# A change to a kernel

A Trainium2 kernel in raw Bass. Each change is traced through the code before it is run; then its result is given, and at the end why.

## The inputs

From the reference program:

~~~python
kernel_name = 'mk_dlrm_tower_d1_rec_r8_e531a7'
~~~

The reference program's inputs, by name, type and shape:

~~~text
dense_ctx: float32 [512, 16]
ids: int32 [512, 39]
tbl_0: float32 [1250, 16]
tbl_1: float32 [12500, 16]
tbl_2: float32 [1250, 16]
tbl_3: float32 [1000, 16]
tbl_4: float32 [125000, 16]
tbl_5: float32 [1000, 16]
tbl_6: float32 [12500, 16]
tbl_7: float32 [12500, 16]
tbl_8: float32 [1000, 16]
tbl_9: float32 [1250, 16]
tbl_10: float32 [12500, 16]
tbl_11: float32 [1250, 16]
tbl_12: float32 [1000, 16]
tbl_13: float32 [1250, 16]
tbl_14: float32 [1000, 16]
tbl_15: float32 [1000, 16]
tbl_16: float32 [12500, 16]
tbl_17: float32 [1250, 16]
tbl_18: float32 [12500, 16]
tbl_19: float32 [1250, 16]
tbl_20: float32 [125000, 16]
tbl_21: float32 [1000, 16]
tbl_22: float32 [1000, 16]
tbl_23: float32 [12500, 16]
tbl_24: float32 [1000, 16]
tbl_25: float32 [1250, 16]
tbl_26: float32 [1250, 16]
tbl_27: float32 [1250, 16]
tbl_28: float32 [12500, 16]
tbl_29: float32 [12500, 16]
tbl_30: float32 [12500, 16]
tbl_31: float32 [125000, 16]
tbl_32: float32 [12500, 16]
tbl_33: float32 [12500, 16]
tbl_34: float32 [12500, 16]
tbl_35: float32 [125000, 16]
tbl_36: float32 [1000, 16]
tbl_37: float32 [125000, 16]
tbl_38: float32 [12500, 16]
W_top1: float32 [400, 512]
b_top1: float32 [512]
W_top2: float32 [512, 256]
b_top2: float32 [256]
W_top3: float32 [256, 1]
L0_rec_f0: float32 [1521, 128]
L0_rec_f1: float32 [4992, 128]
L0_rec_f2: float32 [4992, 128]
~~~

## The kernel

This version passes the check below.

~~~python
from contextlib import ExitStack
import numpy as np
import concourse.bass as bass
from concourse import mybir
F32 = mybir.dt.float32
F32R = mybir.dt.float32r
I32 = mybir.dt.int32
ALU = mybir.AluOpType
ACT = mybir.ActivationFunctionType
AX_X = mybir.AxisListType.X
B = 512
F = 39
D = 16
M = 128
P = 128
FEATURES = 3 * M + 16
H1, H2 = 512, 256
COLS = 512
BLK = 8
GROUPS = B // P
TPG = 4
TILES = GROUPS * TPG
NBLK = COLS // P
LO = 64
KX = LO + F
FG = 10
ROT = 4
C0 = 7
FS = F + 1
SEL_REP = 0
SEL_A = FG
SEL_B = FG + 1
NSEL = FG + 1 + C0
SEL_COLS = NSEL * P + FS
UNITS = FG + 2
SPLIT = 3
WHOLE0 = 3
ITEMS = FG + 1 + C0
AHEAD = 4
def items_of(step):
    cross = [("L1", g) for g in range(FG)]
    if step.place == TILES - 1:
        return cross
    if step.place < 0:
        return [None] * FG + [("A", 0)] + [("B", c) for c in range(C0)]
    first = L0_AT[step.q]
    return cross[:first] + [("A", 0)] + [("B", c) for c in range(C0)] + cross[first:]
def unit_of(step, k):
    items = items_of(step)
    kind, n = items[k]
    if kind == "B":
        at = items.index(("A", 0))
        return at + (0 if n <= WHOLE0 else 1)
    at = items.index(("A", 0)) if ("A", 0) in items else len(items)
    return k if k < at else k - ITEMS + UNITS
def splits_at(item):
    return item is not None and (item[0] == "L1" or item in (("B", 2), ("B", C0 - 1)))
def contracts_at(item):
    return item is not None and (item[0] == "L1" or item in (("B", WHOLE0), ("B", C0 - 1)))
class Step:
    def __init__(self, value, place, group):
        self.value, self.place, self.group = value, place, group
    @property
    def q(self):
        return self.place % TPG
    def back(self, n=1):
        return Step(self.value - n, self.place - n, None)
def units_through(step, u):
    return step.value * UNITS + (2 + u + 1)
def reps_through(step, k):
    return step.value * ITEMS + (1 + C0 + k + 1)
def products_through(step, k, part=1):
    count = {"L1": 2, "A": 0, "B": 1}
    names = items_of(step)[:k + 1]
    here = sum(count[it[0]] for it in names if it is not None)
    if names[-1] is not None and names[-1][0] == "L1" and part == 0:
        here -= 1
    if step.place < 0:
        return here
    return step.value * (2 * FG + C0) + (C0 + here)
def fields_before(q, u):
    order = (3, 0, 1, 2)
    return sum(sum(GATHER_AT[x]) for x in order[:order.index(q)]) + sum(GATHER_AT[q][:u])
def ring(u):
    return u % 3
def bank(k):
    return (1 + C0 + k) % 3
S_AT_LAST = (1, 2, 3, 4, 5)
L0_AT = (4, 4, 4, 4)
S_AT = {0: (1, 3, 4, 5, 6), 1: (1, 3, 5, 7, 9), 2: (1, 3, 5, 7, 9), 3: (1, 3, 5, 7, 9)}
L2_AT = (8, 10, 12)
TOP_AT = (14, 16, 17)
PREP_AT = (13, 13, 14, 15)
X0D_AT = (13, 14)
L2_CUT = (0, 13, 26, F)
DIAG_AT = {0: 13, 1: 13, 2: 13, 3: 13}
LAG = 2
X1_LAG = 1
WARM = (12, 9, 34)
GATHER_AT = {
    3: (0, 0, 1, 0, 2, 1, 1, 1, 1, 1, 1, 0),
    0: (1, 1, 1, 1, 2, 2, 1, 2, 2, 2, 2, 1),
    1: (0, 1, 1, 0, 1, 1, 1, 1, 0, 1, 1, 0),
    2: (0, 1, 0, 1, 1, 1, 0, 0, 0, 0, 0, 0),
}
LAST_GATHER = 2 * TPG - 2
def cross_network(nc, ids, tables, w0a, w0b, w1, w1_w, w2, wt1, bt1, wt2, bt2, wt3, dense_t, selectors, identity, mask8, out):
    with ExitStack() as ctx:
        def sb(name, shape, dt=F32):
            return ctx.enter_context(nc.sbuf_tensor(name, shape, dt))
        def ps(name, shape):
            return ctx.enter_context(nc.psum_tensor(name, shape, F32))
        def sem(name):
            return ctx.enter_context(nc.semaphore(name))
        w1_hi = sb("w1_hi", [P, FG * SPLIT, M], F32R)
        w1_lo = sb("w1_lo", [P, FG * SPLIT, M], F32R)
        w1_whole = sb("w1_whole", [P, FG, M])
        w0_hi = sb("w0_hi", [P, C0, M], F32R)
        w0_lo = sb("w0_lo", [P, C0, M], F32R)
        w0_whole = sb("w0_whole", [P, M])
        w2_sb = sb("w2_sb", [P, F, M])
        wt1_sb = sb("wt1_sb", [P, 4, H1])
        wt2_sb = sb("wt2_sb", [P, H1 // P, H2])
        wt3_sb = sb("wt3_sb", [P, H2 // P])
        bt1_sb = sb("bt1_sb", [P, H1 // P])
        bt2_sb = sb("bt2_sb", [P, H2 // P])
        sel = sb("sel", [KX, SEL_COLS], F32R)
        ident = sb("ident", [P, P])
        mask_sb = sb("mask_sb", [P, BLK])
        tick = sb("tick", [1, 1])
        ids_now = sb("ids_now", [P, F], I32)
        emb = sb("emb", [P, F, D])
        x0_cols = sb("x0_cols", [KX, TPG * COLS], F32R)
        x0_last = sb("x0_last", [KX, COLS], F32R)
        x0_three = sb("x0_three", [P, COLS])
        x0_rows = sb("x0_rows", [P, TPG * NBLK, FS])
        z = sb("z", [P, 2, SPLIT, COLS])
        z_whole = sb("z_whole", [P, 3, COLS])
        z_hi = sb("z_hi", [P, 3, SPLIT, COLS], F32R)
        z_lo = sb("z_lo", [P, 3, SPLIT, COLS], F32R)
        x1_rot = sb("x1_rot", [P, 2, ROT, COLS])
        x2_sb = sb("x2_sb", [P, COLS])
        x2_rows = sb("x2_rows", [P, NBLK, P])
        diag = sb("diag", [P, NBLK, BLK, FS])
        s_sb = sb("s_sb", [P, FS, P])
        r0_tile = sb("r0_tile", [P, 2, NBLK * BLK])
        r0_sb = sb("r0_sb", [P, P])
        r2_sb = sb("r2_sb", [P, P])
        dense_sb = sb("dense_sb", [16, P])
        h1_sb = x2_rows
        h2_sb = sb("h2_sb", [P, H2 // P, P])
        y_sb = sb("y_sb", [1, P])
        w1_raw = s_sb[:, 0:FG * SPLIT, :]
        zf = z[:, :, :, :].rearrange("p a b n -> p (a b n)")
        w0a_raw = x1_rot[:, 0, :, :].rearrange("p a n -> p (a n)")[:, 0:C0 * M].rearrange("p (c m) -> p c m", c=C0)
        w0b_raw = x1_rot[:, 0, :, :].rearrange("p a n -> p (a n)")[:, C0 * M:2 * C0 * M].rearrange("p (c m) -> p c m", c=C0)
        w0_raw = x1_rot[:, 1, :, :].rearrange("p a n -> p (a n)")[:, 0:C0 * M].rearrange("p (c m) -> p c m", c=C0)
        sel_raw = zf[0:KX, 0:SEL_COLS]
        rep = [ps(f"rep{i}", [P, COLS]) for i in range(3)]
        acc0 = ps("acc0", [P, COLS])
        acc1 = [ps(f"acc1_{i}", [P, COLS]) for i in range(2)]
        side = [ps("side_t", [P, COLS]), ps("side_s", [P, COLS])]
        ids_in = sem("ids_in")
        weights_in = sem("weights_in")
        w1_in = sem("w1_in")
        nearly = sem("nearly")
        top_in = sem("top_in")
        dense_in = sem("dense_in")
        blank = sem("blank")
        w0_sum = sem("w0_sum")
        w_hi_done = sem("w_hi_done")
        w_lo_done = sem("w_lo_done")
        gathered = sem("gathered")
        prep_t = sem("prep_t")
        cols_hi = sem("cols_hi")
        cols_lo = sem("cols_lo")
        rows_t = sem("rows_t")
        rows_in = sem("rows_in")
        last_in = sem("last_in")
        rep_ready = sem("rep_ready")
        three_in = sem("three_in")
        prod = sem("prod")
        hi_two = sem("hi_two")
        hi_third = sem("hi_third")
        lo_pool = sem("lo_pool")
        lo_dve = sem("lo_dve")
        unit_done = sem("unit_done")
        x1_in = sem("x1_in")
        x1_turned = sem("x1_turned")
        r0_done = sem("r0_done")
        r0_in = sem("r0_in")
        x2_in = sem("x2_in")
        x2_t = sem("x2_t")
        x2_rows_in = sem("x2_rows_in")
        diag_in = sem("diag_in")
        s_ready = sem("s_ready")
        s_in = sem("s_in")
        r2_ready = sem("r2_ready")
        r2_in = sem("r2_in")
        h1_ready = sem("h1_ready")
        h1_in = sem("h1_in")
        h2_ready = sem("h2_ready")
        h2_in = sem("h2_in")
        y_ready = sem("y_ready")
        y_in = sem("y_in")
        y_out = sem("y_out")
        def prep_bank(g, dq):
            first = isinstance(g, int) and g == 0
            return (side + acc1)[dq] if first else side[dq % 2]
        def turn_quadrants(eng, b, r):
            cut = P - 32 * r
            eng.dma_start(x1_rot[0:cut, b, r, :], x1_rot[32 * r:P, b, 0, :]).then_inc(x1_turned, 16)
            eng.dma_start(x1_rot[cut:P, b, r, :], x1_rot[0:32 * r, b, 0, :]).then_inc(x1_turned, 16)
        block = ctx.enter_context(nc.Block())
        def run_steps(eng, step_of):
            for n in range(TPG - 1):
                step_of(Step(n, n, 0))
            with eng.Fori(0, GROUPS - 2) as g:
                for n in range(TPG - 1, 2 * TPG - 1):
                    step_of(Step(g * TPG + n, n, g + n // TPG))
            for n in range(TILES - TPG - 1, TILES):
                step_of(Step(n, n, n // TPG))
        def wait_low(eng, step, u):
            eng.wait_ge(lo_pool, units_through(step, u))
            eng.wait_ge(lo_dve, units_through(step, u))
        @block.sync
        def _(sp):
            def turn_x1(value, b, rotations=range(1, ROT)):
                sp.wait_ge(x1_in, value + 1)
                for r in rotations:
                    turn_quadrants(sp, b, r)
            def store_y(g):
                sp.wait_ge(y_in, g + 1)
                sp.dma_start(out[bass.ds(g * P, P), :].rearrange("b o -> o b"), y_sb[:, :]).then_inc(y_out, 16)
            def load_dense(g):
                sp.dma_start(dense_sb[:, :], dense_t[:, bass.ds(g * P, P)]).then_inc(dense_in, 16)
            def load_ids(g):
                sp.dma_start(ids_now[:, :], ids[bass.ds(g * P, P), :]).then_inc(ids_in, 16)
            load_ids(0)
            sp.dma_start(sel_raw, selectors[0:KX, :]).then_inc(weights_in, 16)
            sp.dma_start(w0a_raw, w0a).then_inc(weights_in, 16)
            sp.dma_start(w0b_raw, w0b).then_inc(weights_in, 16)
            sp.dma_start(ident[:, :], identity).then_inc(weights_in, 16)
            sp.dma_start(mask_sb[:, :], mask8).then_inc(weights_in, 16)
            sp.dma_start(w1_raw, w1).then_inc(w1_in, 16)
            sp.dma_start(w1_whole[:, :, :], w1_w).then_inc(top_in, 16)
            sp.dma_start(w2_sb[:, :, :], w2).then_inc(top_in, 16)
            sp.dma_start(wt1_sb[:, 0:3, :], wt1[0:3 * P, :].rearrange("(c p) n -> p c n", p=P)).then_inc(top_in, 16)
            sp.dma_start(wt1_sb[0:16, 3, :], wt1[3 * P:FEATURES, :]).then_inc(top_in, 16)
            sp.dma_start(wt2_sb[:, :, :], wt2.rearrange("(c p) n -> p c n", p=P)).then_inc(top_in, 16)
            sp.dma_start(wt3_sb[:, :], wt3).then_inc(top_in, 16)
            sp.dma_start(bt1_sb[:, :], bt1).then_inc(top_in, 16)
            sp.dma_start(bt2_sb[:, :], bt2).then_inc(top_in, 16)
            load_dense(0)
            sp.wait_ge(gathered, 16 * F)
            load_ids(1)
            turn_x1(0, 0, (3, 2))
            def one_step(step):
                if step.q == 3 and step.place <= LAST_GATHER:
                    sp.wait_ge(gathered, step.group * (16 * F) + 32 * F)
                    load_ids(step.group + 2)
                if step.place < TILES - 1:
                    turn_x1(step.value + 1, (step.place + 1) % 2)
                if step.q == 0 and step.place > 0:
                    store_y(step.group - 1)
                    sp.wait_ge(y_out, step.group * 16)
                    load_dense(step.group)
            run_steps(sp, one_step)
            store_y(GROUPS - 1)
            sp.wait_ge(y_out, 16 * GROUPS)
        @block.gpsimd
        def _(pool):
            def gather(f):
                pool.indirect_dma_start(
                    out=emb[:, f, :], out_offset=None, in_=tables[f][:, :],
                    in_offset=bass.IndirectOffsetOnAxis(ap=ids_now[:, f:f + 1], axis=0),
                ).then_inc(gathered, 16)
            def low_part(step, u):
                pool.wait_ge(hi_two, units_through(step, u))
                if step.place >= 0 and not (step.place == 0 and u == 0):
                    pool.wait_ge(unit_done, units_through(step, u - 3))
                pool.tensor_tensor(z_lo[:, ring(u), 0:2, :], z[:, u % 2, 0:2, :], z_hi[:, ring(u), 0:2, :].bitcast(F32),
                                   ALU.subtract).then_inc(lo_pool, 1)
            def one_step(step):
                counts = GATHER_AT[step.q] if step.place <= LAST_GATHER else [0] * UNITS
                for u in range(FG if step.place == TILES - 1 else UNITS):
                    if counts[u] and step.q == 3 and not any(counts[:u]):
                        pool.wait_ge(prep_t, step.group * 4 + 8)
                        pool.wait_ge(ids_in, step.group * 16 + 48)
                    low_part(step, u)
                    for f in range(fields_before(step.q, u), fields_before(step.q, u + 1)):
                        if counts[u]:
                            gather(f)
            pool.wait_ge(ids_in, 16)
            for f in range(F):
                if f == F - 5:
                    pool.memset(tick[:, :], 0.0).then_inc(nearly, 1)
                gather(f)
            before = Step(-1, -1, -1)
            for u in range(FG, UNITS):
                low_part(before, u)
            pool.wait_ge(prep_t, 4)
            pool.wait_ge(ids_in, 32)
            for f in range(sum(GATHER_AT[3])):
                gather(f)
            run_steps(pool, one_step)
        def block_view(ap):
            return ap.rearrange("p (k d b) -> p d k b", d=D, b=BLK)
        @block.scalar
        def _(act):
            def copy(dst, src):
                return act.activation(dst, src, ACT.Copy)
            def columns_hi(g, dq):
                act.wait_ge(prep_t, g * 4 + (dq + 1))
                copy(block_view(x0_cols[0:F, :])[:, 4 * dq:4 * dq + 4],
                     prep_bank(g, dq)[0:F, :].rearrange("p (d k b) -> p d k b", d=4, b=BLK)).then_inc(cols_hi, 1)
            def rows(g, i):
                act.wait_ge(rows_t, g * 2 + (i + 1))
                copy(x0_rows[:, 8 * i:8 * i + 8, :],
                     side[i][:, 0:8 * FS].rearrange("p (k f) -> p k f", f=FS)).then_inc(rows_in, 1)
            def three(step, k):
                act.wait_ge(rep_ready, reps_through(step, k))
                if step.place >= 0:
                    prev = step.back()
                    act.wait_ge(prod, products_through(prev, items_of(prev).index(("B", C0 - 1))))
                copy(x0_three[:, :], rep[bank(k)][:, :]).then_inc(three_in, 1)
            def high_part(step, k):
                u = unit_of(step, k)
                act.wait_ge(prod, products_through(step, k))
                if step.place >= 0 and not (step.place == 0 and u == 0):
                    act.wait_ge(unit_done, units_through(step, u - 3))
                copy(z_hi[:, ring(u), 0:2, :], z[:, u % 2, 0:2, :]).then_inc(hi_two, 1)
                copy(z_hi[:, ring(u), 2, :], z[:, u % 2, 2, :]).then_inc(hi_third, 1)
            def x1_out(step, u):
                act.wait_ge(unit_done, units_through(step, u))
                if step.place >= 1:
                    act.wait_ge(prod, products_through(step.back(), ITEMS - 1))
                copy(x1_rot[:, (step.place + 1) % 2, 0, :], acc0[:, :]).then_inc(x1_in, 1)
            def x2_out(value, b):
                act.wait_ge(unit_done, value * UNITS + (2 + UNITS) if b is not None else 2 + UNITS * value + FG)
                if not (isinstance(value, int) and value == 0):
                    act.wait_ge(x2_t, value)
                copy(x2_sb[:, :], acc1[b if b is not None else value % 2][:, :]).then_inc(x2_in, 1)
            def x2_rows_out(value, after_top):
                act.wait_ge(x2_t, value + 1)
                if not (isinstance(value, int) and value == 0):
                    act.wait_ge(s_ready, value * NBLK)
                if after_top is not None:
                    act.wait_ge(h2_ready, after_top)
                copy(x2_rows[:, :, :], side[0][:, :].rearrange("p (k m) -> p k m", m=P)).then_inc(x2_rows_in, 1)
            def s_out(value, q, blk, groups_read):
                act.wait_ge(s_ready, value * NBLK + (blk + 1))
                if groups_read is not None:
                    act.wait_ge(r2_ready, groups_read)
                    act.wait_ge(h1_ready, groups_read)
                at = 32 * q + BLK * blk
                copy(s_sb[:, :, at:at + BLK],
                     side[(blk + 1) % 2][:, 0:BLK * FS].rearrange("p (b f) -> p f b", f=FS)).then_inc(s_in, 1)
            def r2_out(g):
                act.wait_ge(r2_ready, g + 1)
                copy(r2_sb[:, :], side[0][:, 0:P]).then_inc(r2_in, 1)
            def h1_out(g):
                act.wait_ge(h1_ready, g + 1)
                for c in range(H1 // P):
                    act.activation(h1_sb[:, c, :], side[1][:, c * P:(c + 1) * P], ACT.Relu,
                                   bias=bt1_sb[:, c:c + 1]).then_inc(h1_in, 1)
            def h2_out(g):
                act.wait_ge(h2_ready, g + 1)
                for c in range(H2 // P):
                    act.activation(h2_sb[:, c, :], side[0][:, c * P:(c + 1) * P], ACT.Relu,
                                   bias=bt2_sb[:, c:c + 1]).then_inc(h2_in, 1)
            def y_out_of(g):
                act.wait_ge(y_ready, g + 1)
                copy(y_sb[:, :], side[1][0:1, 0:P]).then_inc(y_in, 1)
            def one_step(step):
                items = items_of(step)
                last = len(items) - 1
                due = {k: [] for k in range(last + 1)}
                if step.place > 0:
                    tile, q = step.value - 1, (step.q - 1) % TPG
                    due[1].append(lambda: x2_out(tile, (step.place - 1) % 2))
                    at = S_AT_LAST if step.place == TILES - 1 else S_AT[step.q]
                    after_top = step.group if step.q == 1 and step.place > 1 else None
                    due[at[0] + LAG].append(lambda: x2_rows_out(tile, after_top))
                    for i in range(NBLK):
                        read = step.group if step.q == 1 and step.place > 1 else None
                        due[min(at[1 + i] + LAG, last)].append(lambda i=i, read=read: s_out(tile, q, i, read))
                if step.q == 0 and step.place > 0:
                    g = step.group - 1
                    due[L2_AT[-1] + LAG].append(lambda: r2_out(g))
                    due[min(TOP_AT[0] + LAG, last)].append(lambda: h1_out(g))
                    due[min(TOP_AT[1] + LAG, last)].append(lambda: h2_out(g))
                    due[min(TOP_AT[2] + LAG, last)].append(lambda: y_out_of(g))
                if step.q == 2 and step.place <= LAST_GATHER:
                    for dq in range(4):
                        due[PREP_AT[dq] + LAG].append(lambda dq=dq: columns_hi(step.group + 1, dq))
                if step.q == 3 and step.place < TILES - 1:
                    for i in range(2):
                        def rows_after_diag(i=i):
                            act.wait_ge(diag_in, step.value + 1)
                            rows(step.group + 1, i)
                        due[min(X0D_AT[i] + LAG, last)].append(rows_after_diag)
                if ("B", C0 - 1) in items:
                    k = items.index(("B", C0 - 1))
                    due[min(k + X1_LAG, last)].append(lambda k=k: x1_out(step, unit_of(step, k)))
                if step.q == 2:
                    act.wait_ge(rep_ready, reps_through(step.back(), 0))
                    act.wait_ge(cols_lo, step.group * 4 + 4)
                    act.wait_ge(cols_hi, step.group * 4 + 4)
                    copy(x0_last[:, :], x0_cols[:, 3 * COLS:4 * COLS]).then_inc(last_in, 1)
                for k, item in enumerate(items):
                    if item[0] == "A":
                        three(step, k)
                    if splits_at(item):
                        high_part(step, k)
                    for f in due[k]:
                        f()
                if step.q == 0 and step.place > 0:
                    act.wait_ge(h1_ready, step.group)
                act.wait_ge(r0_done, step.value + 1)
                copy(r0_sb[:, 32 * step.q:32 * step.q + 32], r0_tile[:, step.place % 2, :]).then_inc(r0_in, 1)
            act.wait_ge(weights_in, 80)
            copy(sel[:, :], sel_raw).then_inc(w_hi_done, 1)
            act.wait_ge(w0_sum, 1)
            copy(w0_hi[:, :, :], w0_raw).then_inc(w_hi_done, 1)
            act.wait_ge(w1_in, 16)
            copy(w1_hi[:, :, :], w1_raw).then_inc(w_hi_done, 1)
            act.wait_ge(blank, 1)
            for dq in range(4):
                columns_hi(0, dq)
            before = Step(-1, -1, -1)
            for k, item in enumerate(items_of(before)):
                if item == ("A", 0):
                    three(before, k)
                    for i in range(2):
                        rows(0, i)
                elif splits_at(item):
                    high_part(before, k)
            act.wait_ge(w_lo_done, 1)
            x1_out(before, UNITS - 1)
            act.wait_ge(x1_in, 1)
            turn_quadrants(act, 0, 1)
            run_steps(act, one_step)
            x2_out(TILES - 1, None)
            x2_rows_out(TILES - 1, None)
            for i in range(NBLK):
                s_out(TILES - 1, TPG - 1, i, None)
            r2_out(GROUPS - 1)
            h1_out(GROUPS - 1)
            h2_out(GROUPS - 1)
            y_out_of(GROUPS - 1)
        @block.vector
        def _(dve):
            def columns_lo(g, dq):
                dve.wait_ge(cols_hi, g * 4 + (dq + 1))
                d = slice(4 * dq, 4 * dq + 4)
                dve.tensor_tensor(block_view(x0_cols[LO:LO + F, :])[:, d],
                                  prep_bank(g, dq)[0:F, :].rearrange("p (d k b) -> p d k b", d=4, b=BLK),
                                  block_view(x0_cols[0:F, :].bitcast(F32))[:, d], ALU.subtract).then_inc(cols_lo, 1)
            def product(step, k):
                kind, n = items_of(step)[k]
                u = unit_of(step, k)
                b = bank(k)
                dve.wait_ge(rep_ready, reps_through(step, k))
                free_whole = step.place >= 0 and not (step.place == 0 and u == 0)
                if kind == "L1":
                    if n == 0:
                        dve.wait_ge(x1_turned, step.value * 96 + 96)
                    x1 = x1_rot[:, step.place % 2, :, :]
                    if free_whole:
                        dve.wait_ge(unit_done, units_through(step, u - 3))
                    dve.tensor_tensor(z_whole[:, ring(u), :], rep[b][:, :], x1[:, SPLIT, :], ALU.mult).then_inc(prod, 1)
                    wait_low(dve, step, u - 2)
                    dve.tensor_tensor(z[:, u % 2, :, :], rep[b][:, None, :].to_broadcast([P, SPLIT, COLS]),
                                      x1[:, 0:SPLIT, :], ALU.mult).then_inc(prod, 1)
                else:
                    if n == 0:
                        dve.wait_ge(three_in, step.value + 2)
                    if n == WHOLE0:
                        if free_whole:
                            dve.wait_ge(unit_done, units_through(step, u - 3))
                        dst = z_whole[:, ring(u), :]
                    else:
                        i = n if n < WHOLE0 else n - WHOLE0 - 1
                        if i == 0 and step.place >= 0:
                            wait_low(dve, step, u - 2)
                        dst = z[:, u % 2, i, :]
                    dve.tensor_tensor(dst, rep[b][:, :], x0_three[:, :], ALU.mult).then_inc(prod, 1)
            def low_part(step, u):
                dve.wait_ge(hi_third, units_through(step, u))
                if step.place >= 0 and not (step.place == 0 and u == 0):
                    dve.wait_ge(unit_done, units_through(step, u - 3))
                dve.tensor_tensor(z_lo[:, ring(u), 2, :], z[:, u % 2, 2, :], z_hi[:, ring(u), 2, :].bitcast(F32),
                                  ALU.subtract).then_inc(lo_dve, 1)
            def spread_rows(step):
                dve.wait_ge(rows_in, step.group * 2 + 2)
                if step.place > 0:
                    dve.wait_ge(s_ready, step.value * NBLK)
                q = step.q
                dve.tensor_tensor(diag[:, :, :, :],
                                  x0_rows[:, 4 * q:4 * q + 4, None, :].to_broadcast([P, NBLK, BLK, FS]),
                                  mask_sb[:, None, :, None].to_broadcast([P, NBLK, BLK, FS]),
                                  ALU.mult).then_inc(diag_in, 1)
            def sum_x1(step):
                dve.wait_ge(x1_in, step.value + 2)
                if step.place >= 1:
                    dve.wait_ge(r0_in, step.value)
                b = (step.place + 1) % 2
                dve.tensor_reduce(r0_tile[:, b, :].rearrange("p (k b) -> p k b", b=BLK),
                                  x1_rot[:, b, 0, :].rearrange("p (k d b) -> p k b d", d=D, b=BLK),
                                  AX_X, ALU.add).then_inc(r0_done, 1)
            def one_step(step):
                items = items_of(step)
                last = len(items) - 1
                due = {k: [] for k in range(last + 1)}
                due[min(DIAG_AT[step.q], last)].append(lambda: spread_rows(step))
                if step.q == 2 and step.place <= LAST_GATHER:
                    for dq in range(4):
                        due[min(PREP_AT[dq] + LAG + 1, last)].append(lambda dq=dq: columns_lo(step.group + 1, dq))
                if ("B", C0 - 1) in items:
                    due[min(items.index(("B", C0 - 1)) + 5, last)].append(lambda: sum_x1(step))
                for k, item in enumerate(items):
                    if item[0] != "A":
                        product(step, k)
                    if k > 0 and splits_at(items[k - 1]):
                        low_part(step, unit_of(step, k - 1))
                    elif k == 0 and step.place > 0:
                        low_part(step, -1)
                    for f in due[k]:
                        f()
            dve.memset(x0_cols[32:LO, :].bitcast(F32), 1.0).then_inc(blank, 1)
            dve.wait_ge(weights_in, 80)
            dve.tensor_tensor(w0_raw, w0a_raw, w0b_raw, ALU.add).then_inc(w0_sum, 1)
            dve.tensor_tensor(w0_whole[:, :], w0a_raw[:, WHOLE0, :], w0b_raw[:, WHOLE0, :], ALU.add).then_inc(w0_sum, 1)
            dve.wait_ge(w_hi_done, 2)
            dve.tensor_tensor(w0_lo[:, :, :], w0_raw, w0_hi[:, :, :].bitcast(F32), ALU.subtract).then_inc(w_lo_done, 1)
            dve.wait_ge(w_hi_done, 3)
            dve.tensor_tensor(w1_lo[:, :, :], w1_raw, w1_hi[:, :, :].bitcast(F32),
                              ALU.subtract).then_inc(w_lo_done, 1)
            for dq in range(4):
                columns_lo(0, dq)
            before = Step(-1, -1, -1)
            for k, item in enumerate(items_of(before)):
                if item is not None and item[0] == "B":
                    product(before, k)
            for u in range(FG, UNITS):
                low_part(before, u)
            sum_x1(before)
            run_steps(dve, one_step)
            low_part(Step(TILES - 1, TILES - 1, None), FG - 1)
        @block.tensor
        def _(pe):
            def columns_t(g, dq):
                for i in range(4):
                    mm = pe.matmul(prep_bank(g, dq)[0:F, i * P:(i + 1) * P], emb[:, :, 4 * dq + i], ident[:, :],
                                   start=True, stop=True)
                mm.then_inc(prep_t, 1)
            def rows_of(g, i):
                pe.wait_ge(cols_hi, g * 4 + 4)
                pe.wait_ge(cols_lo, g * 4 + 4)
                for k in range(8):
                    at = (8 * i + k) * P
                    mm = pe.matmul(side[i][:, k * FS:(k + 1) * FS], x0_cols[:, at:at + P], sel[:, NSEL * P:SEL_COLS],
                                   start=True, stop=True)
                mm.then_inc(rows_t, 1)
            def replicate(step, k):
                n_items = len(items_of(step))
                if k >= n_items:
                    if step.place == TILES - 1:
                        return
                    step = Step(step.value + 1, step.place + 1, None)
                    k -= n_items
                kind, n = items_of(step)[k]
                prev, j = (step, k - 3) if k >= 3 else (step.back(), k - 3 + ITEMS)
                old = items_of(prev)[j]
                if old is not None:
                    if old[0] == "A":
                        pe.wait_ge(three_in, prev.value + 2)
                    else:
                        pe.wait_ge(prod, products_through(prev, j))
                q = step.q if kind == "L1" else (step.q + 1) % TPG
                if kind == "A" and q == 0:
                    pe.wait_ge(cols_hi, step.group * 4 + 8)
                    pe.wait_ge(cols_lo, step.group * 4 + 8)
                cols = x0_last[:, :] if kind == "L1" and q == 3 else x0_cols[:, q * COLS:(q + 1) * COLS]
                which = {"L1": SEL_REP + n, "A": SEL_A, "B": SEL_B + n}[kind]
                pe.matmul(rep[bank(k)][:, :], sel[:, which * P:(which + 1) * P], cols,
                          start=True, stop=True).then_inc(rep_ready, 1)
            def contract(step, k, between=lambda: None):
                kind, n = items_of(step)[k]
                u = unit_of(step, k)
                s = ring(u)
                whole = True
                if kind == "L1":
                    acc, hi, lo, chunks = acc1[step.place % 2], w1_hi, w1_lo, range(SPLIT * n, SPLIT * n + SPLIT)
                    opens, closes, w_whole = n == 0, n == FG - 1, w1_whole[:, n, :]
                    if opens and step.place >= 2:
                        pe.wait_ge(x2_in, step.value - 1)
                else:
                    acc, hi, lo, chunks = acc0, w0_hi, w0_lo, (0, 1, 2) if n == WHOLE0 else (4, 5, 6)
                    opens, closes, w_whole = n == WHOLE0, n != WHOLE0, w0_whole[:, :]
                    whole = n == WHOLE0
                    if opens and step.place >= 0:
                        pe.wait_ge(x1_in, step.value + 1)
                if whole:
                    pe.wait_ge(prod, products_through(step, k, 0))
                    pe.matmul(acc[:, :], w_whole, z_whole[:, s, :], start=opens, stop=False)
                pe.wait_ge(hi_two, units_through(step, u))
                for i, c in enumerate(chunks):
                    if i == 2:
                        pe.wait_ge(hi_third, units_through(step, u))
                    pe.matmul(acc[:, :], hi[:, c, :], z_hi[:, s, i, :], start=False, stop=False)
                    pe.matmul(acc[:, :], lo[:, c, :], z_hi[:, s, i, :], start=False, stop=False)
                between()
                wait_low(pe, step, u)
                for i, c in enumerate(chunks):
                    mm = pe.matmul(acc[:, :], hi[:, c, :], z_lo[:, s, i, :], start=False,
                                   stop=closes and i == SPLIT - 1)
                mm.then_inc(unit_done, 1)
            def x2_transpose(value):
                pe.wait_ge(x2_in, value + 1)
                for i in range(NBLK):
                    mm = pe.transpose(side[0][:, i * P:(i + 1) * P], x2_sb[:, i * P:(i + 1) * P], ident[:, :])
                mm.then_inc(x2_t, 1)
            def s_block(value, i):
                if i == 0:
                    pe.wait_ge(x2_rows_in, value + 1)
                    pe.wait_ge(diag_in, value + 1)
                elif i > 1:
                    pe.wait_ge(s_in, value * NBLK + (i - 1))
                pe.matmul(side[(i + 1) % 2][:, 0:BLK * FS], x2_rows[:, i, :], diag[:, i, :, :].rearrange("p b f -> p (b f)"),
                          start=True, stop=True).then_inc(s_ready, 1)
            def layer2(g, i):
                if i == 0:
                    pe.wait_ge(s_in, g * (TPG * NBLK) + TPG * NBLK)
                    pe.wait_ge(top_in, 128)
                for f in range(L2_CUT[i], L2_CUT[i + 1]):
                    mm = pe.matmul(side[0][:, 0:P], w2_sb[:, f, :], s_sb[:, f, :], start=f == 0, stop=f == F - 1)
                if i == 2:
                    mm.then_inc(r2_ready, 1)
            def top1(g):
                pe.wait_ge(r2_in, g + 1)
                pe.wait_ge(r0_in, g * TPG + TPG)
                pe.wait_ge(dense_in, g * 16 + 16)
                for c in range(H1 // P):
                    cut = slice(c * P, (c + 1) * P)
                    for i, x in enumerate((r0_sb[:, :], s_sb[:, F, :], r2_sb[:, :])):
                        pe.matmul(side[1][:, cut], wt1_sb[:, i, cut], x, start=i == 0, stop=False)
                    mm = pe.matmul(side[1][:, cut], wt1_sb[0:16, 3, cut], dense_sb[:, :], start=False, stop=True)
                mm.then_inc(h1_ready, 1)
            def top2(g):
                pe.wait_ge(h1_in, g * 4 + 4)
                for c in range(H2 // P):
                    cut = slice(c * P, (c + 1) * P)
                    for i in range(H1 // P):
                        mm = pe.matmul(side[0][:, cut], wt2_sb[:, i, cut], h1_sb[:, i, :], start=i == 0, stop=i == 3)
                mm.then_inc(h2_ready, 1)
            def top3(g):
                pe.wait_ge(h2_in, g * 2 + 2)
                for i in range(H2 // P):
                    mm = pe.matmul(side[1][0:1, 0:P], wt3_sb[:, i:i + 1], h2_sb[:, i, :], start=i == 0, stop=i == 1)
                mm.then_inc(y_ready, 1)
            def one_step(step):
                items = items_of(step)
                jobs = {k: [] for k in range(len(items))}
                if step.q == 2:
                    jobs[len(items) - AHEAD - 1].append(lambda: pe.wait_ge(last_in, step.group + 1))
                if step.q == 2 and step.place <= LAST_GATHER:
                    g = step.group + 1
                    def prepare(dq):
                        if dq == 0:
                            pe.wait_ge(gathered, g * (16 * F) + 16 * F)
                        if dq < 2:
                            pe.wait_ge(s_in, step.value * NBLK)
                        else:
                            pe.wait_ge(cols_lo, g * 4 + (dq - 1))
                        columns_t(g, dq)
                    for dq in range(4):
                        jobs[PREP_AT[dq]].append(lambda dq=dq: prepare(dq))
                if step.q == 3 and step.place < TILES - 1:
                    g = step.group + 1
                    def tile_rows(i):
                        pe.wait_ge(s_in, step.value * NBLK)
                        rows_of(g, i)
                    for i in range(2):
                        jobs[X0D_AT[i]].append(lambda i=i: tile_rows(i))
                if step.place > 0:
                    tile = step.value - 1
                    at = S_AT_LAST if step.place == TILES - 1 else S_AT[step.q]
                    def turn():
                        if step.q == 3 and step.place < TILES - 1:
                            pe.wait_ge(cols_lo, step.group * 4 + 7)
                        elif step.q == 1 and step.place > 1:
                            pe.wait_ge(h2_in, step.group * 2)
                        elif step.q == 0:
                            pe.wait_ge(rows_in, step.group * 2 + 2)
                        elif step.place > 1:
                            pe.wait_ge(s_in, tile * NBLK)
                        x2_transpose(tile)
                    def first_block():
                        if step.q == 3 and step.place < TILES - 1:
                            pe.wait_ge(cols_lo, step.group * 4 + 8)
                        elif step.q == 1 and step.place > 1:
                            pe.wait_ge(y_in, step.group)
                        s_block(tile, 0)
                    jobs[at[0]].append(turn)
                    jobs[at[1]].append(first_block)
                    for i in range(1, NBLK):
                        jobs[at[1 + i]].append(lambda i=i: s_block(tile, i))
                if step.q == 0 and step.place > 0:
                    g0 = step.group - 1
                    for i in range(3):
                        jobs[L2_AT[i]].append(lambda i=i: layer2(g0, i))
                    for k, f in zip(TOP_AT, (top1, top2, top3)):
                        jobs[k].append(lambda f=f: f(g0))
                for k, item in enumerate(items):
                    if contracts_at(item):
                        contract(step, k, lambda: replicate(step, k + AHEAD))
                    else:
                        replicate(step, k + AHEAD)
                    for job in jobs[k]:
                        job()
            def keep_warm(n):
                for _ in range(n):
                    pe.matmul(acc0[:, :], sel[:, 0:P], sel[:, P:P + COLS], start=True, stop=True)
            pe.wait_ge(weights_in, 80)
            pe.wait_ge(w_hi_done, 2)
            pe.wait_ge(nearly, 1)
            keep_warm(WARM[0])
            pe.wait_ge(gathered, 16 * F)
            for dq in range(4):
                columns_t(0, dq)
            keep_warm(WARM[1])
            pe.wait_ge(cols_lo, 4)
            before = Step(-1, -1, -1)
            for k in range(FG, FG + 3):
                replicate(before, k)
            rows_of(0, 0)
            rows_of(0, 1)
            replicate(before, FG + 3)
            pe.wait_ge(w_lo_done, 2)
            pe.wait_ge(w0_sum, 2)
            pe.wait_ge(top_in, 128)
            for k in range(FG, ITEMS):
                if k + AHEAD < ITEMS + 3:
                    replicate(before, k + AHEAD)
                if contracts_at(items_of(before)[k]):
                    contract(before, k)
            pe.wait_ge(x1_in, 1)
            keep_warm(WARM[2])
            replicate(before, ITEMS + 3)
            run_steps(pe, one_step)
            pe.wait_ge(s_in, (TILES - 1) * NBLK)
            x2_transpose(TILES - 1)
            for i in range(NBLK):
                s_block(TILES - 1, i)
            for i in range(3):
                layer2(GROUPS - 1, i)
            top1(GROUPS - 1)
            top2(GROUPS - 1)
            top3(GROUPS - 1)
def selector_matrices():
    s = np.zeros((F + 1, SEL_COLS), np.float32)
    for g in range(FG):
        for j in range(4):
            if 4 * g + j < F:
                s[4 * g + j, (SEL_REP + g) * P + 32 * j:(SEL_REP + g) * P + 32 * j + 32] = 1.0
    for r in range(3):
        for f in range(F):
            s[f, SEL_A * P + F * r + f] = 1.0
    for c in range(C0):
        for r in range(3):
            if 3 * c + r <= F // 2:
                for f in range(F):
                    s[(f + 3 * c + r) % F, (SEL_B + c) * P + F * r + f] = 1.0
    for f in range(FS):
        s[f, NSEL * P + f] = 1.0
    full = np.zeros((P, SEL_COLS), np.float32)
    full[0:F + 1] = s
    full[LO:LO + F] = s[0:F]
    return full
def kernel(**inputs):
    import concourse.bacc as bacc
    from concourse.bass_utils import run_bass_kernel_spmd
    f0 = np.asarray(inputs["L0_rec_f0"]).reshape(F, F, M)
    f1 = np.asarray(inputs["L0_rec_f1"]).reshape(F, M, M)
    f2 = np.asarray(inputs["L0_rec_f2"]).reshape(F, M, M)
    w0a = np.zeros((P, C0, M), np.float32)
    w0b = np.zeros((P, C0, M), np.float32)
    for c in range(C0):
        for r in range(3):
            shift = 3 * c + r
            if shift <= F // 2:
                f = np.arange(F)
                w0a[F * r:F * r + F, c] = f0[f, (f + shift) % F]
                if shift:
                    w0b[F * r:F * r + F, c] = f0[(f + shift) % F, f]
    w1 = np.zeros((P, FG * SPLIT, M), np.float32)
    w1_w = np.zeros((P, FG, M), np.float32)
    for g in range(FG):
        for j in range(4):
            if 4 * g + j < F:
                for r in range(ROT):
                    at = 32 * ((j + r) % 4)
                    dst = w1[:, SPLIT * g + r] if r < SPLIT else w1_w[:, g]
                    dst[32 * j:32 * j + 32] = f1[4 * g + j, at:at + 32]
    position = np.arange(P)
    mask8 = (position[:, None] % BLK == np.arange(BLK)[None, :]).astype(np.float32)
    arrays = {
        "ids": np.asarray(inputs["ids"]),
        **{f"tbl_{f}": np.asarray(inputs[f"tbl_{f}"]) for f in range(F)},
        "w0a": w0a, "w0b": w0b, "w1": w1, "w1_w": w1_w,
        "w2": np.ascontiguousarray(f2.transpose(1, 0, 2)),
        "W_top1": np.asarray(inputs["W_top1"]),
        "b_top1": np.ascontiguousarray(np.asarray(inputs["b_top1"]).reshape(H1 // P, P).T),
        "W_top2": np.asarray(inputs["W_top2"]),
        "b_top2": np.ascontiguousarray(np.asarray(inputs["b_top2"]).reshape(H2 // P, P).T),
        "W_top3": np.ascontiguousarray(np.asarray(inputs["W_top3"]).reshape(H2 // P, P).T),
        "dense_t": np.ascontiguousarray(np.asarray(inputs["dense_ctx"]).T),
        "selectors": selector_matrices(),
        "identity": np.eye(P, dtype=np.float32),
        "mask8": mask8,
    }
    nc = bacc.Bacc("TRN2", target_bir_lowering=False, num_devices=1)
    ap = {name: nc.dram_tensor(f"in_{name}_dram", a.shape, mybir.dt.from_np(a.dtype), kind="ExternalInput").ap()
          for name, a in arrays.items()}
    y = nc.dram_tensor("out_0_dram", (B, 1), F32, kind="ExternalOutput").ap()
    cross_network(nc, ap["ids"], [ap[f"tbl_{f}"] for f in range(F)], ap["w0a"], ap["w0b"], ap["w1"], ap["w1_w"], ap["w2"],
                  ap["W_top1"], ap["b_top1"], ap["W_top2"], ap["b_top2"], ap["W_top3"], ap["dense_t"],
                  ap["selectors"], ap["identity"], ap["mask8"], y)
    r = run_bass_kernel_spmd(nc, [{f"in_{name}_dram": a for name, a in arrays.items()}], core_ids=[0])
    return r.results[0]["out_0_dram"]
~~~

## The check

Each version is built for the chip and then run in the instruction-level simulator with its race detector on. The run must end, and the outputs must be finite and agree with the reference within bounds. A version can fail by a data race, a semaphore race, a deadlock, NaN or inf, wrong values, a read of memory that it has not written, or a refusal by the build. The simulator fills memory that was never written with NaN and refuses most reads of bytes that still belong to an earlier tile.

## Change 1, to the kernel above

~~~diff
--- before.py
+++ after.py
@@ -44,15 +44,11 @@
     if step.place < 0:
         return [None] * FG + [("A", 0)] + [("B", c) for c in range(C0)]
     first = L0_AT[step.q]
-    return cross[:first] + [("A", 0)] + [("B", c) for c in range(C0)] + cross[first:]
+    second = first + L0_APART
+    return (cross[:first] + [("A", 0)] + [("B", c) for c in range(WHOLE0 + 1)] + cross[first:second] +
+            [("B", c) for c in range(WHOLE0 + 1, C0)] + cross[second:])
 def unit_of(step, k):
-    items = items_of(step)
-    kind, n = items[k]
-    if kind == "B":
-        at = items.index(("A", 0))
-        return at + (0 if n <= WHOLE0 else 1)
-    at = items.index(("A", 0)) if ("A", 0) in items else len(items)
-    return k if k < at else k - ITEMS + UNITS
+    return sum(contracts_at(item) for item in items_of(step)[:k]) + (FG if step.place < 0 else 0)
 def splits_at(item):
     return item is not None and (item[0] == "L1" or item in (("B", 2), ("B", C0 - 1)))
 def contracts_at(item):
@@ -78,15 +74,20 @@
     if step.place < 0:
         return here
     return step.value * (2 * FG + C0) + (C0 + here)
-def fields_before(q, u):
+def gathers_of(step):
+    if step.place > LAST_GATHER:
+        return (0,) * UNITS, F
+    if step.place < TPG - 1:
+        return GATHER_EARLY[step.place], F - sum(sum(x) for x in GATHER_EARLY[step.place:])
     order = (3, 0, 1, 2)
-    return sum(sum(GATHER_AT[x]) for x in order[:order.index(q)]) + sum(GATHER_AT[q][:u])
+    return GATHER_AT[step.q], sum(sum(GATHER_AT[x]) for x in order[:order.index(step.q)])
 def ring(u):
     return u % 3
 def bank(k):
     return (1 + C0 + k) % 3
 S_AT_LAST = (1, 2, 3, 4, 5)
 L0_AT = (4, 4, 4, 4)
+L0_APART = 0
 S_AT = {0: (1, 3, 4, 5, 6), 1: (1, 3, 5, 7, 9), 2: (1, 3, 5, 7, 9), 3: (1, 3, 5, 7, 9)}
 L2_AT = (8, 10, 12)
 TOP_AT = (14, 16, 17)
@@ -103,6 +104,12 @@
     1: (0, 1, 1, 0, 1, 1, 1, 1, 0, 1, 1, 0),
     2: (0, 1, 0, 1, 1, 1, 0, 0, 0, 0, 0, 0),
 }
+GATHER_FIRST = 13
+GATHER_EARLY = (
+    (0, 1, 0, 1, 1, 1, 0, 1, 0, 1, 0, 0),
+    (0, 1, 0, 1, 1, 1, 1, 1, 0, 1, 1, 0),
+    (0, 1, 1, 1, 1, 1, 0, 0, 0, 0, 0, 0),
+)
 LAST_GATHER = 2 * TPG - 2
 def cross_network(nc, ids, tables, w0a, w0b, w1, w1_w, w2, wt1, bt1, wt2, bt2, wt3, dense_t, selectors, identity, mask8, out):
     with ExitStack() as ctx:
@@ -129,7 +136,9 @@
         mask_sb = sb("mask_sb", [P, BLK])
         tick = sb("tick", [1, 1])
         ids_now = sb("ids_now", [P, F], I32)
+        ids_second = sb("ids_second", [P, F], I32)
         emb = sb("emb", [P, F, D])
+        emb_second = sb("emb_second", [P, F, D])
         x0_cols = sb("x0_cols", [KX, TPG * COLS], F32R)
         x0_last = sb("x0_last", [KX, COLS], F32R)
         x0_three = sb("x0_three", [P, COLS])
@@ -161,6 +170,7 @@
         acc1 = [ps(f"acc1_{i}", [P, COLS]) for i in range(2)]
         side = [ps("side_t", [P, COLS]), ps("side_s", [P, COLS])]
         ids_in = sem("ids_in")
+        second_in = sem("second_in")
         weights_in = sem("weights_in")
         w1_in = sem("w1_in")
         nearly = sem("nearly")
@@ -237,6 +247,7 @@
             def load_ids(g):
                 sp.dma_start(ids_now[:, :], ids[bass.ds(g * P, P), :]).then_inc(ids_in, 16)
             load_ids(0)
+            sp.dma_start(ids_second[:, :], ids[P:2 * P, :]).then_inc(second_in, 16)
             sp.dma_start(sel_raw, selectors[0:KX, :]).then_inc(weights_in, 16)
             sp.dma_start(w0a_raw, w0a).then_inc(weights_in, 16)
             sp.dma_start(w0b_raw, w0b).then_inc(weights_in, 16)
@@ -252,8 +263,6 @@
             sp.dma_start(bt1_sb[:, :], bt1).then_inc(top_in, 16)
             sp.dma_start(bt2_sb[:, :], bt2).then_inc(top_in, 16)
             load_dense(0)
-            sp.wait_ge(gathered, 16 * F)
-            load_ids(1)
             turn_x1(0, 0, (3, 2))
             def one_step(step):
                 if step.q == 3 and step.place <= LAST_GATHER:
@@ -270,10 +279,10 @@
             sp.wait_ge(y_out, 16 * GROUPS)
         @block.gpsimd
         def _(pool):
-            def gather(f):
+            def gather(f, ids_of=ids_now, rows=emb):
                 pool.indirect_dma_start(
-                    out=emb[:, f, :], out_offset=None, in_=tables[f][:, :],
-                    in_offset=bass.IndirectOffsetOnAxis(ap=ids_now[:, f:f + 1], axis=0),
+                    out=rows[:, f, :], out_offset=None, in_=tables[f][:, :],
+                    in_offset=bass.IndirectOffsetOnAxis(ap=ids_of[:, f:f + 1], axis=0),
                 ).then_inc(gathered, 16)
             def low_part(step, u):
                 pool.wait_ge(hi_two, units_through(step, u))
@@ -282,27 +291,30 @@
                 pool.tensor_tensor(z_lo[:, ring(u), 0:2, :], z[:, u % 2, 0:2, :], z_hi[:, ring(u), 0:2, :].bitcast(F32),
                                    ALU.subtract).then_inc(lo_pool, 1)
             def one_step(step):
-                counts = GATHER_AT[step.q] if step.place <= LAST_GATHER else [0] * UNITS
+                counts, fields = gathers_of(step)
                 for u in range(FG if step.place == TILES - 1 else UNITS):
                     if counts[u] and step.q == 3 and not any(counts[:u]):
                         pool.wait_ge(prep_t, step.group * 4 + 8)
-                        pool.wait_ge(ids_in, step.group * 16 + 48)
+                        pool.wait_ge(ids_in, step.group * 16 + 32)
                     low_part(step, u)
-                    for f in range(fields_before(step.q, u), fields_before(step.q, u + 1)):
-                        if counts[u]:
+                    for f in range(fields + sum(counts[:u]), fields + sum(counts[:u + 1])):
+                        if step.place < TPG - 1:
+                            gather(f, ids_second, emb_second)
+                        else:
                             gather(f)
             pool.wait_ge(ids_in, 16)
             for f in range(F):
                 if f == F - 5:
                     pool.memset(tick[:, :], 0.0).then_inc(nearly, 1)
                 gather(f)
+            pool.wait_ge(second_in, 16)
+            for f in range(GATHER_FIRST):
+                gather(f, ids_second, emb_second)
             before = Step(-1, -1, -1)
             for u in range(FG, UNITS):
                 low_part(before, u)
-            pool.wait_ge(prep_t, 4)
-            pool.wait_ge(ids_in, 32)
-            for f in range(sum(GATHER_AT[3])):
-                gather(f)
+            for f in range(GATHER_FIRST, gathers_of(Step(0, 0, 0))[1]):
+                gather(f, ids_second, emb_second)
             run_steps(pool, one_step)
         def block_view(ap):
             return ap.rearrange("p (k d b) -> p d k b", d=D, b=BLK)
@@ -551,8 +563,9 @@
         @block.tensor
         def _(pe):
             def columns_t(g, dq):
+                rows = emb_second if isinstance(g, int) and g == 1 else emb
                 for i in range(4):
-                    mm = pe.matmul(prep_bank(g, dq)[0:F, i * P:(i + 1) * P], emb[:, :, 4 * dq + i], ident[:, :],
+                    mm = pe.matmul(prep_bank(g, dq)[0:F, i * P:(i + 1) * P], rows[:, :, 4 * dq + i], ident[:, :],
                                    start=True, stop=True)
                 mm.then_inc(prep_t, 1)
             def rows_of(g, i):
~~~

### Trace

1. The diff, hunk by hunk.
   - `items_of`: splits the B items at `WHOLE0 + 1` and puts `cross[first:second]` between. `unit_of` becomes a count of contracting items.
   - `fields_before` becomes `gathers_of`. `L0_APART = 0`, `GATHER_FIRST = 13` and `GATHER_EARLY` are new.
   - New SBUF tensors `ids_second` and `emb_second`; new semaphore `second_in`.
   - SP: loads `ids_second`; drops `wait_ge(gathered, 16 * F)` and `load_ids(1)` before `turn_x1`.
   - Pool: `gather` takes its ids and destination; the in-loop `ids_in` threshold falls by 16; group 1's gathers start in the prologue, without `prep_t >= 4` or `ids_in >= 32`.
   - PE: `columns_t` reads `emb_second` when g is the int 1.

2. Does the item order change? With `L0_APART = 0`, `second = 4`, so the list is L1 0..3, A, B0..B3, an empty slice, B4..B6, L1 4..9. That is the old list of 18. The last tile keeps ten cross items.
   New `unit_of`: B0..B3 have four contracting items before them, unit 4; B4..B6 have five, unit 5; the L1 item at k=12 gets 6, where the old formula gave 12-18+12 = 6. For `before`, None contributes nothing and FG is added, so B0 is 10 and B4 is 11. A's unit is not used. Rings and unit counts are unchanged, so this hunk closes.

3. Do the gather counts cover 39 fields? The `GATHER_EARLY` rows sum to 6, 8 and 5, total 19. Starts: place 0 at 39-19 = 20, place 1 at 26, place 2 at 34, ending at 39. The prologue issues 0..12 and then 13..19. Every field of group 1 is gathered once.
   The `GATHER_AT` rows in order 3, 0, 1, 2 sum to 9, 18, 8 and 4, starting at 0, 9, 27 and 35. Each later group also gets 39.

4. Ids. `load_ids(0)` gives `ids_in` 16. At place 3 with g=0, SP waits for `gathered` 1248, loads group 2 and brings `ids_in` to 32; Pool waits `step.group * 16 + 32` = 32. With g=1 both sides reach 48. The final tiles have place 11 or more and gather nothing.
   `ids_second` is loaded once under `second_in`, and `pool.wait_ge(second_in, 16)` precedes its first use. The overwrite of `ids_now` follows 78 completed gathers, and no further gather has been issued then, because Pool is held by `ids_in`. No cycle results: all 78 are issued by place 2, before Pool's wait at place 3.

5. Which `emb` does PE read? Place 0..2 steps carry group 0 as an int, so place 2 transposes g=1 from `emb_second`. At place 6 the group is the loop value plus 1, and the argument is a loop expression for groups 2 and 3, so `emb` is read. Pool refills `emb` at place 3 only after `prep_t >= g*4 + 8`, which covers its previous reader. Group 0 at setup reads `emb`. The names match the writers.

6. Space. `emb_second` takes 39*16*4 = 2496 bytes and `ids_second` 156. Old total in bytes per partition:
   - `w1_hi`, `w1_lo`, `w1_whole` 35840; the w0 trio 7680; `w2_sb` 19968; `wt1_sb`, `wt2_sb` 12288; `wt3_sb`, `bt1_sb`, `bt2_sb` 32; `sel` 9376; `ident`, `mask_sb`, `tick` 548; ids and emb 2652. Running total 88384.
   - `x0_cols`, `x0_last`, `x0_three`, `x0_rows` 14848; the z family 55296; `x1_rot` 16384; `x2_sb`, `x2_rows` 4096; `diag` 5120; `s_sb` 20480. Running total 204608.
   - The r0 and r2 tiles 1280; `dense_sb` 512; `h2_sb` 1024; `y_sb` 512. Total 207936.
   
   The new total is 210588. The Trainium skill's SBUF page leaves about 208 KiB, so about 2,200 bytes remain; 32-byte padding over about forty tensors stays below that.

7. The SP removal. Does `turn_x1(0, 0, (3, 2))` lose its order? It waits `x1_in >= 1`, after the setup contractions that used the sums formed from the raw `w0a_raw` and `w0b_raw`. The gathered wait did not protect `x1_rot`. This closes.

8. The removed Pool waits and `gathered`. PE runs `pe.wait_ge(gathered, 16 * F)`, threshold 624, then `columns_t(0, dq)` on `emb`. Before the change, Pool issued nothing beyond the first 39 gathers until `prep_t >= 4`, which PE produces after that wait. So 624 could only mean that all 39 had landed.
   Now Pool goes from the 39th gather to `pool.wait_ge(second_in, 16)`, met early because that load is SP's second DMA, and then issues thirteen more gathers that also `.then_inc(gathered, 16)`. Does anything order these after PE's wait? `low_part(before, FG)` waits `hi_two`, which depends on PE's work, but it comes after the thirteen gathers in Pool's program. `second_in` comes from SP and says nothing about PE. So nothing does.

9. Can the extra increments really meet 624? Up to 52*16 = 832 increments may be in flight before PE passes. The Trainium skill's DMA page says that each of up to 16 SDMA engines posts its own +1 independently, that nothing orders DMAs across engines, and that two DMAs in flight sharing one semaphore can let the earlier threshold pass before the earlier DMA has landed. For example, one engine has finished 40 gathers while another has finished 38: the sum is still 624, and partitions of field 38 in `emb` are unwritten.
   Sharing Pool's queue does not close this, since engines drain separately. The different destination `emb_second` avoids a write conflict but not the ambiguity of the count.

10. The other waits on `gathered`. At place 2 PE waits 1248; Pool's next gather follows `prep_t >= 8`, produced after that wait, so the count is exact. SP's 1248 at place 3 is exact because the next gather follows `ids_in >= 32`, which follows SP's wait. Later groups repeat this at 1872 and 2496. Only the first wait is ambiguous. The early-place gathers of fields 20..38 come after `low_part(before, ...)`, hence after PE passed 624.

11. Weighing. Order, units, counts, space and buffer selection close. One fault remains: PE's `gathered >= 624` can be met by group 1's increments, since the wait on `prep_t` that kept the two groups apart is gone. The ambiguity holds in the program's ordering on every schedule, while a stale read of `emb` follows only on some. The forecast is a semaphore race on `gathered`; the doubt is whether the checker treats Pool's DMA completions as ordered.

Verdict before the run: it fails with a semaphore race (chance of passing: 24 in 100).

### Result

The version failed with a semaphore race.

~~~text
SemaphoreRace: PE (I-4254) waits for semaphore $111 gathered >= 624, which can be met by Pool (I-210) (incremented it to 16), Pool (I-213) (incremented it to 32), Pool (I-216) (incremented it to 48), Pool (I-219) (incremented it to 64), Pool (I-222) (incremented it to 80), Pool (I-225) (incremented it to 96), Pool (I-228) (incremented it to 112), Pool (I-231) (incremented it to 128), Pool (I-234) (incremented it to 144), Pool (I-237) (incremented it to 160), Pool (I-240) (incremented it to 176), Pool (I-243) (incremented it to 192), Pool (I-246) (incremented it to 208), Pool (I-249) (incremented it to 224), Pool (I-252) (incremented it to 240), Pool (I-255) (incremented it to 256), Pool (I-258) (incremented it to 272), Pool (I-261) (incremented it to 288), Pool (I-264) (incremented it to 304), Pool (I-267) (incremented it to 320), Pool (I-270) (incremented it to 336), Pool (I-273) (incre
~~~

## Trying a fix

Steps 8 and 9 found this: PE (I-4254) waits `gathered >= 624`, which group 1's thirteen prologue gathers can help meet. The printed list is cut at 336. A Pool wait for 624 before those gathers orders their increments after the counted ones, without bringing back `prep_t`.

~~~diff
--- before.py
+++ after.py
@@ -309,4 +309,5 @@
                 gather(f)
             pool.wait_ge(second_in, 16)
+            pool.wait_ge(gathered, 16 * F)
             for f in range(GATHER_FIRST):
                 gather(f, ids_second, emb_second)
~~~

Before the new wait only 39 gathers exist, so 624 means that all have landed, and every later increment follows them. Group 1 still starts in the prologue into `emb_second`, ahead of the transposes. Totals of 1248 and above are unchanged, no space is added, and the gathers need nothing from Pool after issue, so no cycle arises. The remaining risk is a second race, hidden so far, at a later `gathered` wait or at the new buffers. Chance of passing: 88 in 100.

The patched version passed the check.

The run confirms that waiting for group 0's 39 gathers makes 624 exact and that no second race was hidden; the patched version was not run on a chip. It cures the fault. "Ahead of the transposes" is not assured: the same 624 releases both, and nothing puts the gathers first. It gives up overlap of the thirteen gathers with group 0's landing; a completion semaphore of their own would keep that, with the later `gathered` thresholds lowered and a wait on the new semaphore before group 1's transposes.

## Why change 1 failed

An increment that a wait did not count is safe when it is ordered after that wait, or after the increments that the wait counted; group 1's early gathers were ordered after neither. The Trainium skill's DMA page gives the reason: engines post their +1 separately. Before the change, `pool.wait_ge(prep_t, 4)` held these gathers until PE had passed its wait. A chip could transpose unwritten `emb` partitions.

The trace in hindsight. Step 8 decided it, by finding that no wait orders the thirteen early gathers after PE's wait; step 9 gave the arithmetic, and 40 + 38 + 14*39 = 624 recounts. The SBUF total of 210588 bytes and the gather counts 6 + 8 + 5 = 19 also recount. The result settles the doubt in step 11: with no wait between them, the checker did not take these Pool DMA completions as ordered for the wait on `gathered`. Step 10's exact later waits fit the patched version, which keeps the same gates and thresholds.

To carry over. When a prefetch is moved earlier and its old gate is removed, recheck every wait on the completion semaphore it shares with the previous batch: if the new DMAs can be in flight before the previous batch has landed, and before that wait is passed, its threshold no longer identifies the old batch.
